# A change to a kernel

A Trainium2 kernel in raw Bass. Each change is traced through the code before it is run; then its result is given, and at the end why.

## The inputs

From the reference program:

~~~python
kernel_name = 'mk_gnn_ffn_d4_gnn_r32_24a8f5'
~~~

The reference program's inputs, by name, type and shape:

~~~text
x: float32 [3125, 256]
src: int32 [50000]
dst: int32 [50000]
edge_attr_64: float32 [50000, 64]
L0_gnn_W_fc: float32 [256, 256]
L0_gnn_W_e: float32 [64, 256]
L0_gnn_attn_h: float32 [8, 32]
L0_gnn_attn_e: float32 [8, 32]
L0_gnn_attn_t: float32 [8, 32]
L0_gnn_bias: float32 [8, 32]
L0_ffn_Wr: float32 [256, 8]
L0_ffn_br: float32 [8]
L0_ffn_W1: float32 [8, 256, 256]
L0_ffn_b1: float32 [8, 256]
L0_ffn_g1: float32 [8, 256]
L0_ffn_be1: float32 [8, 256]
L0_ffn_m1: float32 [8, 256]
L0_ffn_v1: float32 [8, 256]
L0_ffn_W2: float32 [8, 256, 256]
L0_ffn_b2: float32 [8, 256]
L0_ffn_g2: float32 [8, 256]
L0_ffn_be2: float32 [8, 256]
L0_ffn_m2: float32 [8, 256]
L0_ffn_v2: float32 [8, 256]
L0_ffn_Wo: float32 [8, 256, 256]
L0_ffn_bo: float32 [8, 256]
L1_gnn_Wq: float32 [256, 256]
L1_gnn_bq: float32 [256]
L1_gnn_Wk: float32 [256, 256]
L1_gnn_bk: float32 [256]
L1_gnn_Wv: float32 [256, 256]
L1_gnn_bv: float32 [256]
L1_gnn_Ws: float32 [256, 256]
L1_gnn_bs: float32 [256]
L1_gnn_Wl: float32 [3, 256, 256]
L1_gnn_bl: float32 [3, 256]
L1_gnn_Wr: float32 [3, 256, 256]
L1_gnn_gamma: float32 [3, 256]
L1_gnn_beta: float32 [3, 256]
L1_gnn_alpha_res: float32 []
L1_ffn_Wg: float32 [256, 8]
L1_ffn_bg: float32 [8]
L1_ffn_bias: float32 [8]
L1_ffn_W1: float32 [8, 256, 512]
L1_ffn_b1: float32 [8, 512]
L1_ffn_W2: float32 [8, 512, 256]
L1_ffn_b2: float32 [8, 256]
L2_gnn_W: float32 [256, 256]
L2_gnn_att_src: float32 [4, 64]
L2_gnn_att_dst: float32 [4, 64]
L2_gnn_bias: float32 [256]
L2_ffn_router_w: float32 [8, 256]
L2_ffn_w1: float32 [8, 256, 256]
L2_ffn_b1: float32 [8, 256]
L2_ffn_w2: float32 [8, 256, 256]
L2_ffn_b2: float32 [8, 256]
L3_gnn_W_in: float32 [256, 256]
L3_gnn_b_in: float32 [256]
L3_gnn_W_u0: float32 [320, 256]
L3_gnn_b_u0: float32 [256]
L3_gnn_W_u1: float32 [320, 256]
L3_gnn_b_u1: float32 [256]
L3_gnn_W_ro: float32 [256, 256]
L3_gnn_b_ro: float32 [256]
L3_ffn_W_fx: float32 [256, 512]
L3_ffn_b_fx: float32 [512]
L3_ffn_W_x: float32 [256, 512]
L3_ffn_b_x: float32 [512]
L3_ffn_W_slice: float32 [64, 64]
L3_ffn_b_slice: float32 [64]
L3_ffn_W_q: float32 [64, 64]
L3_ffn_W_k: float32 [64, 64]
L3_ffn_W_v: float32 [64, 64]
L3_ffn_W_out: float32 [512, 256]
L3_ffn_b_out: float32 [256]
L3_ffn_temperature: float32 [1, 8, 1, 1]
~~~

## The kernel

This version passes the check below. Parts that the changes do not touch are left out, as marked.

~~~python
from contextlib import ExitStack
import numpy as np
import concourse.bass as bass
from concourse import mybir
ALU = mybir.AluOpType
ACT = mybir.ActivationFunctionType
F32 = mybir.dt.float32
F32R = mybir.dt.float32r
BF16 = mybir.dt.bfloat16
I32 = mybir.dt.int32
U32 = mybir.dt.uint32
AX_X = mybir.AxisListType.X
ds = bass.ds
P = 128
N = 3125
NT = -(-N // P)
NP_ = NT * P
E = 50000
D = 256
KD = D // P
EA = 64
STEPS = 416
# ... lines 23 to 28 left out
ER, EC = 125, E // 125
BIG = 1.0e30
NE = 8
CH = 5
TOK = CH * P
assert STEPS >= ROWS - 1 + NT - 1 and NT % CH == 0
AC = 272
W = 16
Q = 4
ES = 57
BK = 40
LATE = (60, 69)
PUT0, PUT1, PUT2 = 24, 54, 360
CN = NT * P
CB = P * CN
LOOPS = STEPS // W
GP = Q * P
# ... lines 46 to 49 left out
class Order:
    def __init__(self, eng, sem, start=0):
        self.eng, self.sem, self.at = eng, sem, start
    def then(self, ins):
        ins.then_inc(self.sem, 1)
        self.at = self.at + 1
        return ins
    def wait(self):
        self.eng.wait_ge(self.sem, self.at)
    def link(self, ins):
        self.then(ins)
        self.wait()
class Phase:
    def __init__(self, nc):
        self.nc, self.ctx, self.sems = nc, ExitStack(), []
    def __enter__(self):
        return self
    def sem(self, name):
        s = self.nc.alloc_semaphore(name + "_" + str(self.nc.next_id()))
        self.sems.append(s)
        return s
    def sb(self, name, shape, dt):
        return self.ctx.enter_context(self.nc.sbuf_tensor(name + "_" + str(self.nc.next_id()), shape, dt))
    def ps(self, name, shape, dt=F32):
        return self.ctx.enter_context(self.nc.psum_tensor(name + "_" + str(self.nc.next_id()), shape, dt))
# ... lines 75 to 83 left out
        sb, ps, sem = ph.sb, ph.ps, ph.sem
# ... lines 85 to 97 left out
        first = sb("first", [P, NT], F32)
# ... lines 99 to 110 left out
        loaded, consts, counted, summed, done, own, stored, gown = (
            sem(x) for x in ("loaded", "consts", "counted", "summed", "done", "own", "stored", "gown"))
# ... lines 113 to 180 left out
            def _(pe):
                pe.wait_ge(counted, 1)
                nc.tensor.matmul(cnt_ps[:], ones[0:ER, :], cnt[:], start=True, stop=True).then_inc(summed, 1)
def slot_tables(nc, g):
    with Phase(nc) as ph:
        sb, ps, sem = ph.sb, ph.ps, ph.sem
# ... lines 187 to 200 left out
        turned = ps("turned", [P, 2, 512])
        loaded, own, tabbed, turn, taken, sent, sames, fr, loc_out, row_in = (sem(x) for x in (
            "loaded", "own", "tabbed", "turn", "taken", "sent", "sames", "fr", "loc_out", "row_in"))
# ... lines 204 to 206 left out
            def _(pool):
                for q in range(GROUPS):
                    nc.gpsimd.indirect_dma_start(
                        out=ids_i[:, q, :, :].rearrange("p c l -> p (c l)"), out_offset=None, in_=g.ins["ids"],
                        in_offset=bass.IndirectOffsetOnAxis(ap=g.row_b[:, q:q + 1], axis=0)).then_inc(loaded, 16)
# ... lines 212 to 287 left out
        sb, sem = ph.sb, ph.sem
        self.nc, self.g = nc, g
        self.src_i, self.dst_i, self.lo_i, self.tile_i = (sb(n, [ER, EC], I32) for n in ("src_i", "dst_i", "lo_i", "tile_i"))
        self.src, self.dst, self.lo, self.tile, self.row, self.first, self.part = (
            sb(n, [ER, EC], F32) for n in ("src", "dst", "lo", "tile", "row", "first", "part"))
        self.ends_i, self.ends = sb("ends_i", [P, 2, ROWS], I32), sb("ends", [P, 2, ROWS], F32)
        self.same = sb("same", [P, ROWS], BF16)
        self.loaded, self.own, self.cleared, self.xin, self.rows_in, self.ends_in, self.flagged, self.same_out = (
            sem(x) for x in ("loaded", "own", "cleared", "xin", "rows_in", "ends_in", "flagged", "same_out"))
# ... lines 297 to 317 left out
        src, dst, lo, tile, row, first, part = self.src, self.dst, self.lo, self.tile, self.row, self.first, self.part
# ... lines 319 to 361 left out
def node_rows(nc, g, srcs, w_drams, cols, bias, sinks, ln=False, xn=None, xt=None, relu_add=None, heads=None, puts=(0, 0), early=(), feed=None,
# ... lines 363 to 369 left out
    with Phase(nc) as ph:
        sb, ps, sem = ph.sb, ph.ps, ph.sem
# ... lines 372 to 383 left out
        w_in, own, rows_set, var_set, std_set, turned, taken, multiplied, summed, evacuated, stored = (sem(x) for x in (
# ... lines 385 to 389 left out
        weighed = sb("weighed", [P, KD, D], F32) if per_head else None
        loads = 16 * (len(w_drams) + (1 if bias is not None else 0))
        stores = [(res, table) for _, _, res, table in sinks if table is not None]
# ... lines 393 to 400 left out
        with nc.Block() as block:
            if puts[1]:
                @block.gpsimd
                def _(pool):
                    put_counts(nc, g, pool, *puts)
            elif feed is not None and feed.fetches:
                @block.gpsimd
                def _(pool):
                    feed.fetch(pool)
# ... lines 410 to 416 stand in the diff
                    sp.dma_start(w[:, s_, :, c0:c0 + wd.shape[1]], by_partition(wd)).then_inc(w_in, 16)
                for q, att in enumerate(per_head):
                    sp.dma_start(head_rows[q][:], att.partition_broadcast(P)).then_inc(head_in, 16)
                if bias is not None:
# ... lines 421 to 431 stand in the diff
                if stores:
                    sp.wait_ge(stored, 16 * len(stores) * (NT // CH))
                if pairs is not None:
                    pairs.store(sp)
                if loads:
                    sp.wait_ge(w_in, loads)
            @block.vector
            def _(dve):
# ... lines 440 to 450 left out
                def center(i):
# ... lines 452 to 456 left out
                    for j in range(CH):
                        n = i * CH + j
                        v.tensor_scalar(normal(n), srcs[0][:, n, :], mv[:, b, j, 0:1], rstd[:, b, j:j + 1],
                                        ALU.subtract, ALU.mult).then_inc(rows_set, 1)
# ... lines 461 to 596 left out
def loaded(nc, engine, row, at, n, top):
    _, values = nc.values_load_multi_w_load_instructions(
        row[0:1, ds(at, n)], engines=(engine,), min_val=0, max_val=top,
        skip_runtime_bounds_check_because="the step tables are clamped to this range where they are made")
    return values
class Ring:
    def __init__(self, nc, ph, g, name, width):
        self.nc, self.g = nc, g
        self.rows = ph.sb(f"{name}_rows", [P, W, width], F32)
        self.got = [ph.sem(f"{name}_got{b}") for b in range(Q)]
    def program(self, pool, table, used, at, kept=None):
# ... lines 608 to 617 left out
def edge_sum(nc, g, table, acc, extra, heads=0):
    X = extra.shape[2] if extra is not None else 0
    C = D + X
    with Phase(nc) as ph:
        sb, ps, sem = ph.sb, ph.ps, ph.sem
# ... lines 623 to 628 left out
        zeroed, sel_set, extra_set, msg_set, summed, added, far_set = (sem(x) for x in (
            "zeroed", "sel_set", "extra_set", "msg_set", "summed", "added", "far_set"))
# ... lines 631 to 646 left out
            def _(sp):
                for n in range(STEPS // Q if table is None else 0):
                    b = n % Q
                    if n >= Q:
                        sp.wait_ge(msg_set, n - Q + 1)
                    sp.dma_start(ring.rows[:, b * Q:(b + 1) * Q, :].rearrange("p j d -> p (j d)"), g.slot_rows[n]
                                 ).then_inc(ring.got[b], 16)
# ... lines 654 to 726 left out
        sb, ps, sem = ph.sb, ph.ps, ph.sem
# ... lines 728 to 737 left out
        sel_set, made, read, own, merged, dumped = (sem(x) for x in ("sel_set", "made", "read", "own", "merged", "dumped"))
# ... lines 739 to 741 left out
        dump = sb("dump", [ER, EC], F32) if pairs else None
# ... lines 743 to 748 left out
            def _(pool):
                if pairs:
                    nc.gpsimd.iota(dump[:].rearrange("p (b j) -> p b j", j=BK), [[0, NB], [1, BK]], (NT + 1) * CB, BK,
                                   allow_small_or_imprecise_dtypes=True).then_inc(dumped, 1)
                ring.program(pool, table, read, lambda n: n + DEEP + 1, kept)
# ... lines 754 to 874 left out
        sb, ps, sem = ph.sb, ph.ps, ph.sem
# ... lines 876 to 885 left out
        first = sb("first", [P, STEPS], F32)
# ... lines 887 to 902 left out
        sel_set, made, read, copied, weighed, summed, added = (sem(x) for x in (
            "sel_set", "made", "read", "copied", "weighed", "summed", "added"))
        turned, chained, own, lowered, raised, shrunk, flipped, far_set = (sem(x) for x in (
            "turned", "chained", "own", "lowered", "raised", "shrunk", "flipped", "far_set"))
# ... lines 907 to 925 left out
            def _(sp):
                sp.dma_start(cut[:], g.cut_slots[0:SLOTS].rearrange("(c r l) -> r c l", r=CS, l=P)).then_inc(cut_in, 16)
                for n in range(NG):
                    b = n % Q
                    if n >= Q:
                        sp.wait_ge(sel_set, n - Q + 1)
                    sp.dma_start(locs[:, b, :], g.loc_slots[n * GP:(n + 1) * GP].partition_broadcast(P)).then_inc(locs_in[b], 16)
# ... lines 933 to 993 left out
                def add(k, tile):
                    dve.wait_ge(shrunk, 2 * (k // CS) + 2)
                    dve.wait_ge(added, k)
                    dve.wait_ge(summed, k + 1)
                    to = acc[:, ds(tile, 1), 0:C].rearrange("p a c -> p (a c)")
                    v.scalar_tensor_tensor(to, to, shrink[:, k:k + 1], ps_s[:, k % 3, 0:C], ALU.mult, ALU.add).then_inc(added, 1)
# ... lines 1000 to 1141 left out
    def __init__(self, nc, ph, g):
        self.nc, self.g = nc, g
        self.rows = ph.sb("late_rows", [P, W, D], F32)
        self.got = [ph.sem(f"late_got{b}") for b in range(Q)]
        self.kept = [ph.sem(f"late_kept{b}") for b in range(Q)]
# ... lines 1147 to 1163 left out
        sb, ps, sem = ph.sb, ph.ps, ph.sem
# ... lines 1165 to 1171 left out
        lane = sb("lane", [P, NT, H], F32)
# ... lines 1173 to 1177 left out
        ready, laned, thirds, sel_set, far_set, from_set, made, chosen, parted, copied, summed, read, spread = (sem(x) for x in (
            "ready", "laned", "thirds", "sel_set", "far_set", "from_set", "made", "chosen", "parted", "copied", "summed", "read", "spread"))
        with nc.Block() as block:
            @block.gpsimd
            def _(pool):
                nc.gpsimd.iota(lane[:], [[1, NT], [0, H]], 0, 0, allow_small_or_imprecise_dtypes=True).then_inc(laned, 1)
                for n in range(gathers):
                    late.gather(pool, n)
# ... lines 1186 to 1273 left out
                def add(n):
                    both = ps_b[:, n % 2, :].rearrange("p (j c) -> p j c", c=P)
                    v.tensor_copy(second[:, n * Q:n * Q + Q, :], both[:, :, H:2 * H])
                    dve.wait_ge(parted, n + 1)
                    if n >= 2:
                        dve.wait_ge(read, n - 1)
                    v.tensor_tensor(total[:, n % 2, :, :], part[:, n % 2, :, :], both[:, :, 0:H], ALU.add).then_inc(summed, 1)
# ... lines 1281 to 1315 left out
def late_sum(nc, g, late, have, acc, extra, heads):
    X = extra.shape[2]
# ... lines 1318 to 1321 left out
    place, at = [], [0, 0]
# ... lines 1323 to 1326 left out
        sb, ps, sem = ph.sb, ph.ps, ph.sem
# ... lines 1328 to 1333 left out
        zeroed, sel_set, extra_set, msg_v, msg_p, summed, added, far_set = (sem(x) for x in (
            "zeroed", "sel_set", "extra_set", "msg_v", "msg_p", "summed", "added", "far_set"))
# ... lines 1336 to 1438 left out
        sb, ps, sem = ph.sb, ph.ps, ph.sem
# ... lines 1440 to 1446 left out
        over = sb("over", [1, 2, H, C], F32)
# ... lines 1448 to 1452 left out
        cut_in, own, laid, turned, kept, ended, lined, carried, begun, topped, back, taken = (sem(x) for x in (
            "cut_in", "own", "laid", "turned", "kept", "ended", "lined", "carried", "begun", "topped", "back", "taken"))
# ... lines 1455 to 1457 left out
                def _(pool):
                    put_counts(nc, g, pool, *puts)
            if late is not None:
                @block.gpsimd
                def _(pool):
                    for n in range(*gathers):
                        late.gather(pool, n)
# ... lines 1465 to 1547 left out
        sb, ps, sem = ph.sb, ph.ps, ph.sem
# ... lines 1549 to 1559 left out
        based, used, summed, sel_set, whole, halved, combined, rectified, turned, taken, made, split, spread, final = (sem(x) for x in (
            "based", "used", "summed", "sel_set", "whole", "halved", "combined", "rectified", "turned", "taken", "made", "split", "spread", "final"))
# ... lines 1562 to 1575 left out
            def _(pool):
                nc.gpsimd.iota(behind[:], [[-P, NT]], 0, 0, allow_small_or_imprecise_dtypes=True).then_inc(based, 1)
# ... lines 1578 to 1689 left out
        turn, loaded = ph.sem("turn"), ph.sem("loaded")
        with nc.Block() as block:
            @block.sync
            def _(sp):
                for out, in_ in loads:
                    sp.dma_start(out, in_).then_inc(loaded, 16)
                if loads:
                    sp.wait_ge(loaded, 16 * len(loads))
# ... lines 1698 to 1726 left out
    at = {k: n for n, k in enumerate(inner)}
# ... lines 1728 to 1731 left out
        sb, ps, sem = ph.sb, ph.ps, ph.sem
        hid = [sb(f"hid{l}", [P, 2, dims[l + 1] // P, TOK], F32) for l in range(L)]
        b_out = sb("b_out", [P, NE, D], F32)
# ... lines 1735 to 1737 left out
        ps_y = ps("ps_y", [P, 4, 512])
        b_in, made, shaped, made_y, added, stored, wc_in, based = (sem(x) for x in (
            "b_in", "made", "shaped", "made_y", "added", "stored", "wc_in", "based"))
        with nc.Block() as block:
            @block.sync
            def _(sp):
                sp.dma_start(b_out[:].rearrange("p e d -> p (e d)"), row_bc(b_last.rearrange("e d -> (e d)"))).then_inc(b_in, 16)
                for e in range(NE):
                    sp.wait_ge(w_in[e], 16 * (L + 1))
            @block.gpsimd
            def _(pool):
                put_counts(nc, g, pool, PUT1, PUT2)
# ... lines 1750 to 1827 left out
            def _(sp):
                for to, of in pairs:
                    sp.dma_start(to, of).then_inc(out, 16)
                sp.wait_ge(out, 16 * len(pairs))
# ... lines 1832 to 1835 left out
        sb = ph.sb
# ... lines 1837 to 1860 left out
        edge_sum(nc, g, None, tail.acc, weights, heads=8)
# ... lines 1862 to 1869 left out
def ffn0(nc, g, tail):
    with Phase(nc) as ph:
        sb = ph.sb
# ... lines 1873 to 1878 left out
        w_in = [ph.sem(f"w_in{e}") for e in range(NE)]
        node_rows(nc, g, [g.x], [(g.ins["L0_ffn_Wr"], 0, 0)], NE, g.ins["L0_ffn_br"], [(0, NE, w, None)], ln=True, xt=xt, puts=(PUT0, PUT1),
                  early=[(ws[l][:, e, :, :], by_partition(mats[l][e]), w_in[e]) for e in range(NE) for l in range(3)], feed=tail)
# ... lines 1882 to 1891 left out
        bulk(nc, steps + [("v", lambda v: v.tensor_copy(g.deg[:], tail.acc[:, :, D + 8]))], loads=[(vec[q][:], (g.ins["L0_ffn_vec1"], g.ins["L0_ffn_vec2"])[q]) for q in range(2)])
        experts(nc, g, xt, [(g.ins["L0_ffn_W1"], ACT.Relu, vec[0][:, 1, :, :], vec[0][:, 0, :, :]),
# ... lines 1894 to 1902 stand in the diff
        self.picked = sb("picked", [P, 2, CH, NE], F32)
        self.m1, self.idx = sb("m1", [P, NT], F32), sb("idx", [P, CH], F32)
        self.region = sb("region", [P, NE], F32)
# ... lines 1906 to 1916 stand in the diff
            sem(x) for x in ("rows_in", "own", "chosen", "counted", "ranked", "placed", "apart", "raised"))
    def load(self, sp):
        for to, of in zip(self.rows, self.bias_rows):
# ... lines 1920 to 1929 left out
    def pick(self, dve, i):
        v, o = self.nc.vector, self.o
        at = slice(i * CH, i * CH + CH)
        w, oh, oh2, eq, rest = self.w[:, at, :], self.oh[:, at, :], self.oh2[:, at, :], self.eq, self.rest
        wide = lambda a: a.unsqueeze(2).broadcast_to([P, CH, NE])
        across = lambda a: a.unsqueeze(1).broadcast_to([P, CH, NE])
        iota = across(self.g.lane[:, 0:NE])
        def largest(of, top, hot):
            o.link(v.tensor_reduce(top, of, AX_X, ALU.max))
            o.link(v.tensor_tensor(eq[:], of, wide(top), ALU.is_lt))
            o.link(v.scalar_tensor_tensor(eq[:], eq[:], 100.0, iota, ALU.mult, ALU.add))
            o.link(v.tensor_reduce(self.idx[:], eq[:], AX_X, ALU.min))
            o.link(v.tensor_tensor(hot, iota, wide(self.idx[:]), ALU.is_equal))
# ... lines 1943 to 1948 stand in the diff
    def count(self, pe, i, ps_n):
# ... lines 1950 to 1955 left out
    def rank(self, dve, i, ps_n):
        v, o = self.nc.vector, self.o
        at = slice(i * CH, i * CH + CH)
        dve.wait_ge(self.counted, i + 1)
        for j in range(CH):
            n = i * CH + j
            o.link(v.tensor_tensor(self.run[:, n + 1, :], self.run[:, n, :], ps_n[:, 128 + j * NE:128 + (j + 1) * NE], ALU.add))
        o.link(v.tensor_tensor(self.place[:], ps_n[:, 0:CH * NE].rearrange("p (t e) -> p t e", e=NE), self.run[:, at, :], ALU.add))
        for c, hot in enumerate((self.oh, self.oh2)):
# ... lines 1965 to 1971 stand in the diff
                for c in range(2):
                    self.nc.gpsimd.indirect_dma_start(
                        out=self.g.moe_x, out_offset=bass.IndirectOffsetOnAxis(ap=self.into[:, c, t:t + 1], axis=0),
                        in_=xn[:, t, :], in_offset=None).then_inc(self.placed, 16)
    def exponent(self, act):
        act.wait_ge(self.apart, 1)
        self.nc.scalar.activation(self.slots.w1[:], self.slots.w1[:], ACT.Exp).then_inc(self.raised, 1)
    def list_tiles(self, dve):
        v, o, w0, w1 = self.nc.vector, self.o, self.slots.w0, self.slots.w1
        v.tensor_sub(w1[:], w1[:], self.m1[:]).then_inc(self.apart, 1)
        o.link(v.tensor_sub(self.many[:], self.run[:, NT, :], self.region[:]))
        o.link(v.tensor_scalar(self.many_i[:], self.many[:], float(P - 1), None, ALU.add))
# ... lines 1984 to 2009 stand in the diff
def routed_experts(nc, g, xn, w_first, func, b1, wl, b_out, w_in, LOADS, route, skip=False):
    F = w_first.shape[2]
    M = F // P
    R = 3
    eid = route.eid
    TOP = (NE * NT + NE - 1) * P
# ... lines 2016 to 2022 stand in the diff
        ps_t = ps("ps_t", [P, R, 512])
        ps_h = ps("ps_h", [P, R, 512])
        ps_y = ps("ps_y", [P, 2, 512])
# ... lines 2026 to 2033 stand in the diff
            @block.sync
            def _(sp):
                def load(j, row):
                    sp.dma_start(xs[:, j, :], g.moe_x[ds(row, P), :]).then_inc(xs_in[j], 16)
                def load_first(j, e):
                    sp.dma_start(wf[:, j, :, :], w_first[ds(e, 1), :, :].rearrange("a (k p) c -> p (a k) c", p=P)).then_inc(wf_in[j], 16)
                es = loaded(nc, mybir.EngineType.SP, eid, 0, R, NE - 1)
# ... lines 2041 to 2043 left out
                sp.wait_ge(route.placed, 16 * 2 * NT)
                for j in range(R):
                    load(j, rows[j])
                with nc.sync.Fori(0, ES // R - 1) as i:
                    es = loaded(nc, mybir.EngineType.SP, eid, i * R + R, R, NE - 1)
# ... lines 2049 to 2054 stand in the diff
            @block.tensor
            def _(pe):
                pe.sem_inc(made, R)
                pe.sem_inc(made_y, R)
                def turn(i, j):
                    i, j = at(i, j)
                    pe.wait_ge(xs_in[j], i * 16 + 16)
                    pe.wait_ge(taken, i * R + j + 1)
# ... lines 2063 to 2065 left out
                def first(i, j):
                    i, j = at(i, j)
                    pe.wait_ge(wf_in[j], i * 16 + 16)
                    pe.wait_ge(taken, i * R + j + 1 + R)
                    pe.wait_ge(shaped, i * R + j + 1)
# ... lines 2071 to 2076 left out
                def last(i, j, e):
                    pe.wait_ge(shaped, i * R + j + 1 + R)
                    pe.wait_ge(added, i * R + j + 1 + (2, 0, 1)[j])
# ... lines 2080 to 2082 left out
                    ins.then_inc(made_y, 1)
# ... lines 2084 to 2091 left out
                pe.wait_ge(w_in, LOADS)
# ... lines 2093 to 2099 left out
            def _(act):
                a = nc.scalar
                act.sem_inc(taken, R)
                act.sem_inc(shaped, R)
                def take(i, j):
# ... lines 2105 to 2107 left out
                    a.activation(xs_t[:, j, :, :].rearrange("p k n -> p (k n)"), ps_t[:, j, 0:D], ACT.Copy).then_inc(taken, 1)
                def shape(i, j, e):
                    i, j = at(i, j)
                    act.wait_ge(made, i * R + j + 1 + R)
                    act.wait_ge(made_y, i * R + j + 1)
                    for m in range(M):
# ... lines 2114 to 2190 stand in the diff
    def __init__(self, nc, ph, g, hv, top):
        self.nc, self.g, self.hv, self.top = nc, g, hv, top
# ... lines 2193 to 2198 stand in the diff
            self.nc.gpsimd.indirect_dma_start(
                out=self.top[:, n, :], out_offset=None, in_=self.g.seg_rows,
                in_offset=bass.IndirectOffsetOnAxis(ap=self.g.seg_end[:, n:n + 1], axis=0)).then_inc(self.found[n // CH], 16)
    def finish(self, dve, i):
        dve.wait_ge(self.found[i], CH * 16)
        at = self.hv[:, i * CH:(i + 1) * CH, :]
        self.nc.vector.tensor_tensor(at, at, self.top[:, i * CH:(i + 1) * CH, :], ALU.add).then_inc(self.finished, 1)
        dve.wait_ge(self.finished, i + 1)
class EdgeRows:
    fetches = False
    def __init__(self, nc, ph, g, bias):
        self.nc, self.g, self.of = nc, g, bias
        self.acc = ph.sb("acc", [P, NT, AC], F32)
        self.bias = ph.sb("bias", [P, D], F32)
# ... lines 2213 to 2218 stand in the diff
        if i == 0:
            self.o = Order(dve, self.own)
# ... lines 2221 to 2223 left out
        at = slice(i * CH, i * CH + CH)
# ... lines 2225 to 2229 left out
        dve.sem_inc(self.finished, 1)
class LoopRows:
    fetches = False
    def __init__(self, nc, ph, g, bias):
        self.nc, self.g, self.of = nc, g, bias
        self.acc = ph.sb("acc", [P, NT, AC], F32)
        self.hw = ph.sb("hw", [P, NT, D], F32)
        self.cols = ph.sb("cols", [P, NT, 8], F32)
        self.bias = ph.sb("bias", [P, D], F32)
# ... lines 2239 to 2244 stand in the diff
            self.o = Order(dve, self.own)
            dve.wait_ge(self.bias_in, 16)
        at = slice(i * CH, i * CH + CH)
# ... lines 2248 to 2255 left out
        dve.sem_inc(self.finished, 1)
def gnn1(nc, g):
    with Phase(nc) as ph:
        sb = ph.sb
        acc = sb("acc", [P, NT, D + 1], F32)
        with Phase(nc) as p2:
            q = p2.sb("q", [P, NT, D], F32)
            with Phase(nc) as p3:
                k, own = p3.sb("k", [P, NT, D], F32), p3.sb("own", [P, NT, D], F32)
                v_ = acc[:, :, 0:D]
                node_rows(nc, g, [g.x], [(g.ins["L1_gnn_Wq"], 0, 0), (g.ins["L1_gnn_Wk"], 0, D), (g.ins["L1_gnn_Wv"], 0, 2 * D), (g.ins["L1_gnn_Ws"], 0, 3 * D)],
                          4 * D, g.ins["L1_gnn_b"], [(0, D, q, None), (D, 2 * D, k, g.tab_kv[:, 0:D]), (2 * D, 3 * D, v_, g.tab_kv[:, D:2 * D]), (3 * D, 4 * D, own, g.tab_own)],
                          ln=True, puts=(PUT2, EC))
# ... lines 2269 to 2303 left out
        mean_layers(nc, g, h, acc[:, :, 0:D], rdeg, wlr, bl)
def ffn1(nc, g, mix):
# ... lines 2306 to 2318 stand in the diff
        hw, cols, acc = tail.hw, tail.cols, tail.acc
        a_s = sb("a_s", [P, NT, 4], F32)
# ... lines 2321 to 2328 left out
        with Phase(nc) as p2:
            logits, shift, loop_e = (p2.sb(n, [P, STEPS, 4], F32) for n in ("logits", "shift", "loop_e"))
# ... lines 2331 to 2342 left out
        den, shf, has = acc[:, :, D:D + 4], acc[:, :, D + 4:D + 8], acc[:, :, D + 8:D + 9]
        end = sb("end", [P, NT, 1], F32)
# ... lines 2345 to 2353 left out
                  ("v", lambda v: v.reciprocal(den, den))])
def ffn2(nc, g, mix, tail):
# ... lines 2356 to 2368 stand in the diff
    with Phase(nc) as ph:
        sb, ps, sem = ph.sb, ph.ps, ph.sem
# ... lines 2371 to 2374 left out
        run = sb("run", [P, Q, KD, GP], F32)
        back = sb("back", [P, W, D], F32)
# ... lines 2377 to 2382 left out
        w_in, zeroed, made, turned, ran, returned, taken = (sem(x) for x in (
            "w_in", "zeroed", "made", "turned", "ran", "returned", "taken"))
        with nc.Block() as block:
# ... lines 2386 to 2397 left out
            def _(sp):
                for h in range(2):
                    sp.dma_start(w[h * EA:(h + 1) * EA, :], w_dram).then_inc(w_in, 16)
# ... lines 2401 to 2493 left out
        sb = ph.sb
# ... lines 2495 to 2503 left out
def ffn3(nc, g):
    H, G, C = 8, 64, 64
    M = H // 2
    with Phase(nc) as ph:
        sb = ph.sb
# ... lines 2509 to 2511 left out
        mix = sb("mix", [P, M, D], F32)
# ... lines 2513 to 2519 left out
    sb = ph.sb
# ... lines 2521 to 2525 left out
    node_rows(nc, g, [g.x], [], 0, None, [], ln=True, xt=xt)
    with Phase(nc) as p2:
        sb, ps, sem = p2.sb, p2.ps, p2.sem
# ... lines 2529 to 2535 left out
        clear, w_in, wx_in, small_in, turned, taken, spread, made, own, placed = (sem(x) for x in (
            "clear", "w_in", "wx_in", "small_in", "turned", "taken", "spread", "made", "own", "placed"))
# ... lines 2538 to 2550 left out
            def _(pool):
                nc.gpsimd.memset(wsl[:], 0.0).then_inc(clear, 1)
                nc.gpsimd.iota(real[:], [[1, 1]], (NT - 1) * P, 1, allow_small_or_imprecise_dtypes=True).then_inc(placed, 1)
# ... lines 2554 to 2571 left out
            def _(act):
                for k in range(KD):
                    act.wait_ge(turned, k + 1)
                    nc.scalar.activation(wx_t[:, k, :, :].rearrange("p m n -> p (m n)"), ps_w[:, k, :], ACT.Copy).then_inc(taken, 1)
# ... lines 2576 to 2646 left out
                def keep(t):
                    act.wait_ge(tmade, t + 1)
                    a.activation(wt[:, :, t * P:(t + 1) * P], ps_t[:].rearrange("p (m n) -> p m n", m=M), ACT.Copy).then_inc(ttaken, 1)
# ... lines 2650 to 2662 left out
                def add(t):
                    dve.wait_ge(lmade, t + 1)
                    if t >= 3:
                        dve.wait_ge(wset, t - 2)
                    v.tensor_tensor(flat(z[:, t % 3, :, :]), ps_l[:, t % 2, :], bz[:], ALU.add).then_inc(added, 1)
# ... lines 2668 to 2733 left out
        def _(pool):
            pool.wait_ge(b_in, 16)
            nc.gpsimd.tensor_tensor(g.x[:], g.x[:], bias[:].unsqueeze(1).broadcast_to([P, NT, D]), ALU.add)
        @block.sync
        def _(sp):
            sp.dma_start(bias[:], row_bc(g.ins["L3_ffn_b_out"])).then_inc(b_in, 16)
            for t, s_ in ((wq[:], g.ins["L3_ffn_W_q"]), (wk[:], g.ins["L3_ffn_W_k"]), (wv[:], g.ins["L3_ffn_W_v"]),
                          (wout[:], g.ins["L3_ffn_W_out"].rearrange("(h c) d -> c h d", c=C))):
                sp.dma_start(t, s_).then_inc(w_in, 16)
            sp.wait_ge(w_in, 64)
# ... lines 2744 to 2780 left out
        def _(act):
            act.wait_ge(own, 12)
            nc.scalar.activation(at[:], at[:], ACT.Exp).then_inc(own, 1)
# ... lines 2784 to 2815 left out
def slices_out(nc, g, ph, wt, mix, M):
# ... lines 2817 to 2819 left out
    with nc.Block() as block:
        @block.sync
        def _(sp):
            for i in range(NT // CH):
                sp.wait_ge(added, i * CH + CH)
                sp.dma_start(tile_rows(g.out[i * TOK:(i + 1) * TOK, :]), g.x[:, i * CH:(i + 1) * CH, :]).then_inc(stored, 16)
            sp.wait_ge(stored, 16 * (NT // CH))
        @block.tensor
        def _(pe):
            for t in range(NT):
                if t >= 8:
                    pe.wait_ge(added, t - 7)
                for m in range(M):
                    ins = nc.tensor.matmul(ps_o[:, t % 8, 0:D], wt[:, m, t * P:(t + 1) * P], mix[:, m, :], start=m == 0, stop=m == M - 1)
                ins.then_inc(made, 1)
        @block.vector
        def _(dve):
            for t in range(NT):
                dve.wait_ge(made, t + 1)
                nc.vector.tensor_tensor(g.x[:, t, :], g.x[:, t, :], ps_o[:, t % 8, 0:D], ALU.add).then_inc(added, 1)
def build(nc, ins, out):
    g = Net()
    g.ins, g.out = ins, out
    def dram(name, shape, dt=F32):
        return nc.dram_tensor(name, shape, dt, kind="Internal").ap()
    with ExitStack() as ctx:
        def sb(name, shape, dt=F32):
            return ctx.enter_context(nc.sbuf_tensor(name, shape, dt))
# ... lines 2848 to 2856 left out
        g.seg_rows = dram("seg_rows", [EP + P, D])
        g.tab_kv = dram("tab_kv", [NP_, 2 * D])
# ... lines 2859 to 2866 stand in the diff
        g.slot1 = sb("slot1", [P, STEPS])
        g.pidx = sb("pidx", [P, 1])
# ... lines 2869 to 2889 left out
        with Phase(nc) as ph:
            tail = EdgeRows(nc, ph, g, g.ins["L0_gnn_bias"])
# ... lines 2892 to 2948 left out
~~~

## The check

Each version is built for the chip and then run in the instruction-level simulator with its race detector on. The run must end, and the outputs must be finite and agree with the reference within bounds. A version can fail by a data race, a semaphore race, a deadlock, NaN or inf, wrong values, a read of memory that it has not written, or a refusal by the build. The simulator fills memory that was never written with NaN and refuses most reads of bytes that still belong to an earlier tile.

## Change 1, to the kernel above

~~~diff
--- before.py
+++ after.py
@@ -410,7 +410,7 @@
             elif route is not None:
                 @block.gpsimd
                 def _(pool):
-                    route.scatter(pool, xn)
+                    route.scatter(pool)
             @block.sync
             def _(sp):
                 for wd, s_, c0 in w_drams:
@@ -421,11 +421,15 @@
                     sp.dma_start(brow[:, 0:cols], bias.partition_broadcast(P)).then_inc(w_in, 16)
                 if feed is not None:
                     feed.load(sp)
+                for i in range(NT // CH if feed is not None and not stores else 0):
+                    feed.load_more(sp, i)
                 if route is not None:
                     route.load(sp)
                 for to, of, landed in early:
                     sp.dma_start(to, of).then_inc(landed, 16)
                 for i in range(NT // CH if stores else 0):
+                    if feed is not None:
+                        feed.load_more(sp, i)
                     sp.wait_ge(evacuated, i * CH + CH)
                     for res, table in stores:
                         sp.dma_start(tile_rows(table[i * TOK:(i + 1) * TOK, :]), res[:, i * CH:(i + 1) * CH, :]).then_inc(stored, 16)
@@ -1894,9 +1898,10 @@
                             (g.ins["L0_ffn_W2"], ACT.Relu, vec[1][:, 1, :, :], vec[1][:, 0, :, :])],
                 g.ins["L0_ffn_Wo"], g.ins["L0_ffn_bo"], w, ws, w_in)
 class Router:
-    def __init__(self, nc, ph, g, slots, w, bias_rows):
+    def __init__(self, nc, ph, g, slots, w, bias_rows, xn):
         sb, sem = ph.sb, ph.sem
-        self.nc, self.g, self.slots, self.w, self.bias_rows = nc, g, slots, w, bias_rows
+        self.nc, self.g, self.slots, self.w, self.bias_rows, self.xn = nc, g, slots, w, bias_rows, xn
+        self.numbered = sem("numbered")
         self.before, self.ones = sb("before", [P, P], F32), sb("ones", [P, P], F32)
         self.oh, self.oh2 = sb("oh", [P, NT, NE], F32), sb("oh2", [P, NT, NE], F32)
         self.eq, self.rest, self.place, self.part = (sb(n, [P, CH, NE], F32) for n in ("eq", "rest", "place", "part"))
@@ -1906,11 +1911,11 @@
         self.run = sb("run", [P, NT + 1, NE], F32)
         self.slot_f = sb("slot_f", [P, 2, NT], F32)
         self.into = sb("into", [P, 2, NT], I32)
-        self.shift, self.all = sb("shift", [P, NE], F32), sb("all", [P, NT, NE], F32)
-        self.moved = sb("moved", [P, 2, NT], F32)
         self.many_i = sb("many_i", [P, NE], I32)
         self.many, self.end = sb("many", [P, NE], F32), sb("end", [P, NE], F32)
-        self.past, self.tile = sb("past", [1, ES + 3, NE], F32), sb("tile", [1, ES + 3], F32)
+        self.past, self.tile = sb("past", [P, ES + 3, NE], F32), sb("tile", [P, ES + 3], F32)
+        self.expert, self.stop, self.over, self.dump = (sb(n, [P, ES + 3], F32) for n in ("expert", "stop", "over", "dump"))
+        self.mask, self.beyond = sb("mask", [P, ES + 3], I32), sb("beyond", [P, 1], F32)
         self.eid, self.row = sb("eid", [1, ES + 3], I32), sb("row", [1, ES + 3], I32)
         self.rows = [sb(f"row{n}", [P, NE], F32) for n in range(len(bias_rows))]
         self.rows_in, self.own, self.chosen, self.counted, self.ranked, self.placed, self.apart, self.raised = (
@@ -1943,6 +1948,7 @@
         for r in self.rows:
             o.link(v.tensor_tensor(w, w, across(r[:]), ALU.add))
         largest(w, self.m1[:, at], oh)
+        o.then(v.tensor_copy(self.xn[:, at, D + 1], self.idx[:]))
         o.link(v.scalar_tensor_tensor(rest[:], oh, -BIG, w, ALU.mult, ALU.add))
         largest(rest[:], self.slots.w1[:, at], oh2)
         v.tensor_tensor(self.picked[:, i % 2, :, :], oh, oh2, ALU.add).then_inc(self.chosen, 1)
@@ -1965,7 +1971,10 @@
             o.link(v.tensor_tensor(self.part[:], self.place[:], hot[:, at, :], ALU.mult))
             o.link(v.tensor_reduce(self.slot_f[:, c, at], self.part[:], AX_X, ALU.add))
         v.tensor_copy(self.into[:, :, at], self.slot_f[:, :, at]).then_inc(self.ranked, 1)
-    def scatter(self, pool, xn):
+    def scatter(self, pool):
+        xn = self.xn
+        self.nc.gpsimd.iota(xn[:].bitcast(I32)[:, :, D], [[P, NT]], 0, 1).then_inc(self.numbered, 1)
+        pool.wait_ge(self.numbered, 1)
         for i in range(NT // CH):
             pool.wait_ge(self.ranked, i + 1)
             for t in range(i * CH, i * CH + CH):
@@ -1984,26 +1993,33 @@
         o.link(v.tensor_scalar(self.many_i[:], self.many_i[:], 7, None, ALU.arith_shift_right))
         o.link(v.tensor_copy(self.many[:], self.many_i[:]))
         o.link(v.tensor_tensor_scan(self.end[:], self.ones[:, 0:NE], self.many[:], 0.0, ALU.mult, ALU.add))
-        o.link(v.tensor_sub(self.shift[:], self.end[:], self.many[:]))
-        o.link(v.scalar_tensor_tensor(self.shift[:], self.shift[:], float(P), self.region[:], ALU.mult, ALU.subtract))
         o.then(v.tensor_scalar(self.many[:], self.many[:], -1.0, float(NT), ALU.mult, ALU.add))
-        o.link(v.tensor_tensor(self.past[:], self.end[0:1, :].unsqueeze(1).broadcast_to([1, ES + 3, NE]),
-                               self.g.lane[0:1, 0:ES + 3].unsqueeze(2).broadcast_to([1, ES + 3, NE]), ALU.is_le))
+        over_tiles = lambda a: a.unsqueeze(1).broadcast_to([P, ES + 3, NE])
+        o.link(v.tensor_tensor(self.past[:], over_tiles(self.end[:]),
+                               self.g.lane[:, 0:ES + 3].unsqueeze(2).broadcast_to([P, ES + 3, NE]), ALU.is_le))
         o.link(v.tensor_reduce(self.tile[:], self.past[:], AX_X, ALU.add))
-        o.link(v.tensor_scalar(self.eid[:], self.tile[:], float(NE - 1), None, ALU.min))
-        o.link(v.tensor_tensor(self.past[:], self.past[:], self.many[0:1, :].unsqueeze(1).broadcast_to([1, ES + 3, NE]), ALU.mult))
+        o.then(v.tensor_scalar(self.expert[:], self.tile[:], float(NE - 1), None, ALU.min))
+        o.link(v.tensor_scalar(self.eid[:], self.tile[0:1, :], float(NE - 1), None, ALU.min))
+        o.link(v.tensor_tensor(self.past[:], self.past[:], over_tiles(self.many[:]), ALU.mult))
         o.link(v.tensor_reduce(self.tile[:], self.past[:], AX_X, ALU.add))
-        o.link(v.tensor_tensor(self.tile[:], self.tile[:], self.g.lane[0:1, 0:ES + 3], ALU.add))
-        o.link(v.tensor_scalar(self.row[:], self.tile[:], float(P), None, ALU.mult))
-        for c, hot in enumerate((self.oh, self.oh2)):
-            o.link(v.tensor_tensor(self.all[:], hot[:], self.shift[:].unsqueeze(1).broadcast_to([P, NT, NE]), ALU.mult))
-            o.link(v.tensor_reduce(self.moved[:, c, :], self.all[:], AX_X, ALU.add))
-        o.link(v.tensor_add(self.slot_f[:], self.slot_f[:], self.moved[:]))
-        o.link(v.tensor_copy(self.slots.slot[:], self.slot_f[:]))
+        o.link(v.tensor_tensor(self.tile[:], self.tile[:], self.g.lane[:, 0:ES + 3], ALU.add))
+        o.link(v.tensor_scalar(self.row[:], self.tile[0:1, :], float(P), None, ALU.mult))
         dve.wait_ge(self.raised, 1)
         o.link(v.tensor_scalar(w0[:], w1[:], 1.0, None, ALU.add))
         o.link(v.reciprocal(w0[:], w0[:]))
         o.link(v.tensor_mul(w1[:], w1[:], w0[:]))
+    def mark_ends(self, dve):
+        v, o = self.nc.vector, self.o
+        over_tiles = lambda a: a.unsqueeze(1).broadcast_to([P, ES + 3, NE])
+        o.then(v.tensor_scalar(self.beyond[:], self.g.pidx[:], float(2 * NP_), None, ALU.add))
+        o.link(v.tensor_tensor(self.past[:], over_tiles(self.g.lane[:, 0:NE]),
+                               self.expert[:].unsqueeze(2).broadcast_to([P, ES + 3, NE]), ALU.is_equal))
+        o.link(v.tensor_tensor(self.past[:], self.past[:], over_tiles(self.run[:, NT, :]), ALU.mult))
+        o.link(v.tensor_reduce(self.stop[:], self.past[:], AX_X, ALU.add))
+        o.link(v.scalar_tensor_tensor(self.stop[:], self.tile[:], -float(P), self.stop[:], ALU.mult, ALU.add))
+        o.link(v.tensor_scalar(self.over[:], self.stop[:], self.g.pidx[:], None, ALU.is_le))
+        o.then(v.tensor_scalar(self.mask[:], self.over[:], -1.0, None, ALU.add))
+        o.link(v.tensor_scalar(self.dump[:], self.over[:], self.beyond[:], None, ALU.mult))
 def last_layer(wl, b_out, w_last, b_last, landed):
     return ([(wl[:, e, :, :], by_partition(w_last[e]), landed) for e in range(NE)] +
             [(b_out[:, e, :], b_last[e].partition_broadcast(P), landed) for e in range(NE)])
@@ -2016,7 +2032,9 @@
     with Phase(nc) as ph:
         sb, ps, sem = ph.sb, ph.ps, ph.sem
         wf = sb("wf", [P, R, KD, F], F32)
-        xs = sb("xs", [P, R, D], F32)
+        xs = sb("xs", [P, R, D + 2], F32)
+        own_id, other = sb("own_id", [P, 2], I32), sb("other", [P, 2], F32)
+        into = sb("into", [P, 2 * R], I32)
         xs_t = sb("xs_t", [P, R, KD, P], F32)
         hid = sb("hid", [P, R, M, P], F32)
         y = sb("y", [P, R, D], F32)
@@ -2026,8 +2044,8 @@
         xs_in = [sem(f"xs_in{b}") for b in range(R)]
         wf_in = [sem(f"wf_in{b}") for b in range(R)]
         out = [sem(f"out{b}") for b in range(R)]
-        turned, taken, made, shaped, made_y, added, skipped = (sem(x) for x in (
-            "turned", "taken", "made", "shaped", "made_y", "added", "skipped"))
+        turned, taken, made, shaped, made_y, added, skipped, parted, aimed = (sem(x) for x in (
+            "turned", "taken", "made", "shaped", "made_y", "added", "skipped", "parted", "aimed"))
         def at(i, j):
             return (i, j) if j < R else (i + 1, j - R)
         with nc.Block() as block:
@@ -2049,6 +2067,7 @@
                     rows = loaded(nc, mybir.EngineType.SP, route.row, i * R + R, R, TOP)
                     for j in range(R):
                         sp.wait_ge(turned, i * R + j + 1)
+                        sp.wait_ge(aimed, i * R + j + 1)
                         load(j, rows[j])
                         sp.wait_ge(made, i * R + j + 1 + R)
                         load_first(j, es[j])
@@ -2114,77 +2133,101 @@
                         ins = a.activation(hid[:, j, m, :], ps_h[:, j, m * P:(m + 1) * P], func,
                                            bias=b1[:, ds(e, 1), m:m + 1].rearrange("p a c -> p (a c)"))
                     ins.then_inc(shaped, 1)
-                def keep(i, j):
-                    act.wait_ge(added, i * R + j + 1 + R)
-                    act.dma_start(g.moe_y[ds((i * R + j) * P, P), :], y[:, j, :]).then_inc(out[j], 16)
-                def body(i, before, more):
+                def body(i, more):
                     es = loaded(nc, mybir.EngineType.Activation, eid, i * R, R + 1, NE - 1)
                     for j in range(R):
                         if more or j + 2 < R:
                             take(i, j + 2)
                         if more or j + 1 < R:
                             shape(i, j + 1, es[j + 1])
-                        if j:
-                            keep(i, j - 1)
-                        elif before:
-                            keep(i - 1, R - 1)
                 act.wait_ge(w_in, LOADS)
                 take(0, 0)
                 take(0, 1)
                 shape(0, 0, loaded(nc, mybir.EngineType.Activation, eid, 0, 1, NE - 1)[0])
-                body(0, False, True)
-                with nc.scalar.Fori(1, ES // R - 1) as i:
-                    body(i, True, True)
-                body(ES // R - 1, True, False)
-                keep(ES // R - 1, R - 1)
+                with nc.scalar.Fori(0, ES // R - 1) as i:
+                    body(i, True)
+                body(ES // R - 1, False)
+            @block.gpsimd
+            def _(pool):
+                for n in range(ES):
+                    pool.wait_ge(aimed, n + 1)
+                    pool.wait_ge(added, n + 1 + R)
+                    nc.gpsimd.indirect_dma_start(
+                        out=g.back_rows, out_offset=bass.IndirectOffsetOnAxis(ap=into[:, n % (2 * R):n % (2 * R) + 1], axis=0),
+                        in_=y[:, n % R, :], in_offset=None).then_inc(out[n % R], 16)
                 for b in range(R):
-                    act.wait_ge(out[b], 16 * (ES // R))
+                    pool.wait_ge(out[b], 16 * (ES // R))
             @block.vector
             def _(dve):
                 v = nc.vector
+                def aim(n):
+                    at = n % (2 * R)
+                    dve.wait_ge(xs_in[n % R], 16 * (n // R) + 16)
+                    v.tensor_tensor(own_id[:, n % 2:n % 2 + 1], xs[:].bitcast(I32)[:, n % R, D:D + 1], route.mask[:, n:n + 1],
+                                    ALU.bitwise_and).then_inc(parted, 1)
+                    v.tensor_scalar(other[:, n % 2:n % 2 + 1], xs[:, n % R, D + 1:D + 2], route.expert[:, n:n + 1], float(NP_),
+                                    ALU.not_equal, ALU.mult).then_inc(parted, 1)
+                    dve.wait_ge(parted, 2 * n + 2)
+                    if n >= 2 * R:
+                        dve.wait_ge(out[n % R], 16 * (n // R - 1))
+                    v.scalar_tensor_tensor(into[:, at:at + 1], own_id[:, n % 2:n % 2 + 1], other[:, n % 2:n % 2 + 1], route.dump[:, n:n + 1],
+                                           ALU.add, ALU.add).then_inc(aimed, 1)
+                def add(n, e):
+                    dve.wait_ge(made_y, n + 1 + R)
+                    if n >= R:
+                        dve.wait_ge(out[n % R], 16 * (n // R))
+                    v.tensor_tensor(y[:, n % R, :], ps_y[:, n % R % 2, 0:D], b_out[:, ds(e, 1), :].rearrange("p a c -> p (a c)"),
+                                    ALU.add).then_inc(added, 1)
                 dve.sem_inc(added, R)
+                route.mark_ends(dve)
+                aim(0)
+                aim(1)
                 if skip:
-                    v.tensor_add(g.x[:], g.x[:], xn[:]).then_inc(skipped, 1)
+                    v.tensor_add(g.x[:], g.x[:], xn).then_inc(skipped, 1)
                     dve.wait_ge(skipped, 1)
                 dve.wait_ge(w_in, LOADS)
-                with nc.vector.Fori(0, ES // R) as i:
-                    es = loaded(nc, mybir.EngineType.DVE, eid, i * R, R, NE - 1)
-                    for j in range(R):
-                        dve.wait_ge(made_y, i * R + j + 1 + R)
-                        dve.wait_ge(out[j], i * 16)
-                        v.tensor_tensor(y[:, j, :], ps_y[:, j % 2, 0:D], b_out[:, ds(es[j], 1), :].rearrange("p a c -> p (a c)"),
-                                        ALU.add).then_inc(added, 1)
+                for n in range(ES):
+                    if n % R == 0:
+                        es = loaded(nc, mybir.EngineType.DVE, eid, n, R, NE - 1)
+                    if n + 2 < ES:
+                        aim(n + 2)
+                    add(n, es[n % R])
 class Slots:
     def __init__(self, ph):
         self.w0, self.w1 = ph.sb("w0", [P, NT], F32), ph.sb("w1", [P, NT], F32)
-        self.slot = ph.sb("slot", [P, 2, NT], I32)
         self.back = ph.sb("back", [P, CH, 2, D], F32)
 class Chosen:
     fetches = True
     def __init__(self, nc, ph, g, slots):
         self.nc, self.g = nc, g
-        self.w0, self.w1, self.slot, self.back = slots.w0, slots.w1, slots.slot, slots.back
+        self.w0, self.w1, self.back = slots.w0, slots.w1, slots.back
         self.found = [ph.sem(f"found{b}") for b in range(CH)]
-        self.mixed, self.finished = ph.sem("mixed"), ph.sem("finished")
+        self.weighed, self.half, self.mixed, self.finished = (ph.sem(x) for x in ("weighed", "half", "mixed", "finished"))
+    def load_chunk(self, sp, i):
+        for t in range(i * CH, i * CH + CH):
+            if t >= CH:
+                sp.wait_ge(self.mixed, t - CH + 1)
+            for c in range(2):
+                sp.dma_start(self.back[:, t % CH, c, :], self.g.back_rows[c * NP_ + t * P:c * NP_ + (t + 1) * P, :]).then_inc(self.found[t % CH], 16)
     def load(self, sp):
-        pass
+        self.load_chunk(sp, 0)
+        self.load_chunk(sp, 1)
+    def load_more(self, sp, i):
+        if i + 2 < NT // CH:
+            self.load_chunk(sp, i + 2)
     def fetch(self, pool):
         for t in range(NT):
-            if t >= CH:
-                pool.wait_ge(self.mixed, 2 * (t - CH) + 2)
-            for c in range(2):
-                self.nc.gpsimd.indirect_dma_start(
-                    out=self.back[:, t % CH, c, :], out_offset=None, in_=self.g.moe_y,
-                    in_offset=bass.IndirectOffsetOnAxis(ap=self.slot[:, c, t:t + 1], axis=0)).then_inc(self.found[t % CH], 16)
+            pool.wait_ge(self.found[t % CH], 32 * (t // CH) + 32)
+            first = self.back[:, t % CH, 0, :]
+            self.nc.gpsimd.tensor_scalar(first, first, self.w0[:, t:t + 1], None, ALU.mult).then_inc(self.weighed, 1)
+            pool.wait_ge(self.weighed, t + 1)
+            self.nc.gpsimd.tensor_tensor(self.g.x[:, t, :], self.g.x[:, t, :], first, ALU.add).then_inc(self.half, 1)
     def finish(self, dve, i):
         for t in range(i * CH, i * CH + CH):
-            dve.wait_ge(self.found[t % CH], 32 * (t // CH) + 32)
-            for c, by in enumerate((self.w0, self.w1)):
-                if c:
-                    dve.wait_ge(self.mixed, 2 * t + 1)
-                self.nc.vector.scalar_tensor_tensor(self.g.x[:, t, :], self.back[:, t % CH, c, :], by[:, t:t + 1], self.g.x[:, t, :],
-                                                    ALU.mult, ALU.add).then_inc(self.mixed, 1)
-        dve.wait_ge(self.mixed, 2 * (i * CH + CH))
+            dve.wait_ge(self.half, t + 1)
+            self.nc.vector.scalar_tensor_tensor(self.g.x[:, t, :], self.back[:, t % CH, 1, :], self.w1[:, t:t + 1], self.g.x[:, t, :],
+                                                ALU.mult, ALU.add).then_inc(self.mixed, 1)
+        dve.wait_ge(self.mixed, i * CH + CH)
         dve.sem_inc(self.finished, 1)
 class Highest:
     fetches = True
@@ -2193,6 +2236,8 @@
         self.found = [ph.sem(f"found{q}") for q in range(CH)]
         self.finished = ph.sem("finished")
     def load(self, sp):
+        pass
+    def load_more(self, sp, i):
         pass
     def fetch(self, pool):
         for n in range(NT):
@@ -2213,6 +2258,8 @@
         self.bias_in, self.own, self.finished = ph.sem("bias_in"), ph.sem("own"), ph.sem("finished")
     def load(self, sp):
         sp.dma_start(self.bias[:], row_bc(self.of)).then_inc(self.bias_in, 16)
+    def load_more(self, sp, i):
+        pass
     def finish(self, dve, i):
         v = self.nc.vector
         den = self.acc[:, :, D:D + 8]
@@ -2239,6 +2286,8 @@
         self.bias_in, self.own, self.finished = ph.sem("bias_in"), ph.sem("own"), ph.sem("finished")
     def load(self, sp):
         sp.dma_start(self.bias[:], row_bc(self.of)).then_inc(self.bias_in, 16)
+    def load_more(self, sp, i):
+        pass
     def finish(self, dve, i):
         v = self.nc.vector
         if i == 0:
@@ -2306,13 +2355,13 @@
     with Phase(nc) as ph:
         sb = ph.sb
         b1 = sb("b1", [P, NE, 4], F32)
-        xn = sb("xn", [P, NT, D], F32)
+        xn = sb("xn", [P, NT, D + 2], F32)
         w = sb("w", [P, NT, NE], F32)
         wl, b_out, w_in = sb("wl", [P, NE, 4, D], F32), sb("b_out", [P, NE, D], F32), ph.sem("w_in")
-        route = Router(nc, ph, g, mix, w, (g.ins["L1_ffn_bg"], g.ins["L1_ffn_bias"]))
+        route = Router(nc, ph, g, mix, w, (g.ins["L1_ffn_bg"], g.ins["L1_ffn_bias"]), xn)
         early = last_layer(wl, b_out, g.ins["L1_ffn_W2"], g.ins["L1_ffn_b2"], w_in) + [(b1[:], g.ins["L1_ffn_b1"], w_in)]
-        node_rows(nc, g, [g.x], [(g.ins["L1_ffn_Wg"], 0, 0)], NE, None, [(0, NE, w, None)], ln=True, xn=xn, early=early, route=route)
-        routed_experts(nc, g, xn, g.ins["L1_ffn_W1"], ACT.Relu, b1, wl, b_out, w_in, 16 * len(early), route)
+        node_rows(nc, g, [g.x], [(g.ins["L1_ffn_Wg"], 0, 0)], NE, None, [(0, NE, w, None)], ln=True, xn=xn[:, :, 0:D], early=early, route=route)
+        routed_experts(nc, g, xn[:, :, 0:D], g.ins["L1_ffn_W1"], ACT.Relu, b1, wl, b_out, w_in, 16 * len(early), route)
 def gnn2(nc, g, mix, tail):
     with Phase(nc) as ph:
         sb = ph.sb
@@ -2356,13 +2405,13 @@
     with Phase(nc) as ph:
         sb = ph.sb
         b1 = sb("b1", [P, NE, 2], F32)
-        xn = sb("xn", [P, NT, D], F32)
+        xn = sb("xn", [P, NT, D + 2], F32)
         w = sb("w", [P, NT, NE], F32)
         wl, b_out, w_in = sb("wl", [P, NE, 2, D], F32), sb("b_out", [P, NE, D], F32), ph.sem("w_in")
-        route = Router(nc, ph, g, mix, w, ())
+        route = Router(nc, ph, g, mix, w, (), xn)
         early = last_layer(wl, b_out, g.ins["L2_ffn_w2"], g.ins["L2_ffn_b2"], w_in) + [(b1[:], g.ins["L2_ffn_b1"], w_in)]
-        node_rows(nc, g, [g.x], [(g.ins["L2_ffn_router_w"], 0, 0)], NE, None, [(0, NE, w, None)], ln=True, xn=xn, early=early, route=route, feed=tail)
-        routed_experts(nc, g, xn, g.ins["L2_ffn_w1"], ACT.Gelu, b1, wl, b_out, w_in, 16 * len(early), route, skip=True)
+        node_rows(nc, g, [g.x], [(g.ins["L2_ffn_router_w"], 0, 0)], NE, None, [(0, NE, w, None)], ln=True, xn=xn[:, :, 0:D], early=early, route=route, feed=tail)
+        routed_experts(nc, g, xn[:, :, 0:D], g.ins["L2_ffn_w1"], ACT.Gelu, b1, wl, b_out, w_in, 16 * len(early), route, skip=True)
 def edge_max(nc, g, table, w_dram):
     R = 3
     HG = GP // 2
@@ -2859,8 +2908,8 @@
         g.tab_own = dram("tab_own", [NP_, D])
         g.tab8 = dram("tab8", [NP_, D + 8])
         g.slot_rows = dram("slot_rows", [STEPS // Q, P, Q * D])
-        g.moe_x = g.slot_rows.rearrange("n p (j d) -> (n p j) d", d=D)
-        g.moe_y = dram("moe_y", [ES * P, D])
+        g.moe_x = dram("moe_x", [(NE * NT + NE) * P, D + 2])
+        g.back_rows = dram("back_rows", [3 * NP_ + P, D])
         g.ident = sb("ident", [P, P])
         g.identb = sb("identb", [P, P], BF16)
         g.lane = sb("lane", [P, P])
~~~

### Trace

1. The hunks, in order.
 - node_rows: `route.scatter(pool)` loses its argument. SP gains `feed.load_more(sp, i)`, either before `route.load` or inside the store loop.
 - Router: takes `xn`, adds semaphore `numbered`. `past` and `tile` widen to P partitions; `expert, stop, over, dump, mask, beyond` are new; `shift, all, moved` go.
 - pick: copies `idx` into column D+1 of `xn`. scatter: iota writes ids into column D as int32.
 - list_tiles: slot shifting removed. `mark_ends` is new.
 - routed_experts: `xs` is D+2 wide; `own_id, other, into, parted, aimed` are new. ACT's `keep` goes, and Pool scatters `y` to `g.back_rows`. The DVE loop is unrolled over ES=57.
 - Slots/Chosen: plain SP loads of `back_rows`; Pool adds the first half, DVE the second.
 - Highest, EdgeRows, LoopRows: an empty `load_more`.
 - ffn1, ffn2: `xn` is [P, NT, D+2].
 - build: `moe_x` is its own DRAM tensor instead of a view of `slot_rows`; `back_rows` has 3*NP_+P rows.

2. Are the new columns of `xn` written before the scatter? Column D: the iota, then `pool.wait_ge(self.numbered, 1)`. Its pattern gives 128*t+p. Column D+1: `o.then(v.tensor_copy(...))`, followed by `o.link(...)`, whose wait counts both increments. That wait precedes both the next write of `idx` and `ranked`, on which Pool waits. Columns 0:D are disjoint bytes. Closed.

3. Tile arithmetic. NP_=3200 and `end` is the running total of tiles over the experts. For tile k, `tile` = k plus the sum of (25-many) over passed experts, so the row is in the region of the expert. `stop = run[NT,e] - 128*tile`, and `over` is 1 where stop <= p. `mask` is then 0, otherwise -1 (all bits). A valid row gets `into` = id, or id+3200 when the expert differs from the first choice: c=0 and c=1 of `back_rows`. An invalid row gets 6400+p, plus 0 or 3200. The largest is 9727, inside 3*3200+128=9728 rows. In bounds, even for a NaN in column D+1, where not_equal is true.

4. Row bounds of `moe_x`: 208*128 rows. TOP=207*128, plus P, is the end exactly. The largest loaded tile index is 17*3+3+2=56. With at least 50 used tiles (6400 slots), if padding tokens are routed, the row is at most 206*128. In bounds.

5. `aim` and buffers. aim(0), aim(1), then in trip n aim(n+2), add(n). At n=6, `into` slot 0 is reused after `out[0] >= 16`, the scatter of tile 0. For n=56: slot 2, `out[2] >= 16*17`, which covers tile 50. `xs` slot j is reloaded after `aimed >= i*R+j+1`, when its reads are finished through `parted`. `y` reuse: add(3) waits `out[0] >= 16`. At the end Pool waits `out[b]` 16*19, for 57 scatters. These counts agree.

6. Can aim(n+2) before add(n) deadlock? Load n+2 needs `turned` and `aimed` of tile n-1, and the earlier SP step needs `made` of tile n-2. DVE has finished aim(n-1) and add(n-1) by then, and the latter followed made_y of n-1, later than made of n-2. `turned` of n-1 is needed by that same tile's later stages. No cycle in the printed lines.

7. Chosen. `load_chunk` for t=10 waits `mixed >= 6`; DVE's finish(1) supplies that at t=5. `found[0]` at t=5 is awaited at 64. The next increments come only after `mixed`, so the two loads cannot be confused with later ones. Pool's in-place multiply is followed by `weighed`; its add by `half`; DVE then adds. In the store loop, load_more(0) needs mixed up to 10, which does not depend on the stores of chunk 0. All four printed feeds have `load_more`. Closed.

8. Do two scatters write the same dump row at once? Pool issues n and n+1 without waiting for `out[n]`. If several tail tiles are wholly beyond, each aims at 6400+p or 9600+p. The Trainium skill's DMA page says nothing orders two DMAs but the completion semaphore, so the same DRAM rows can be written by two unordered DMAs. Those rows are never read: `load_chunk` reads c*3200+..., below 6400. The values are harmless, but a detector that resolves rows could report it; this stays a possible fault.

9. What do the rows of a partial tile hold? Before, `g.moe_x = g.slot_rows.rearrange(...)`: 416*128=53248 rows that the graph layer reads as data. Now `g.moe_x = dram("moe_x", ...)`, whose printed writer is only the router's scatter, 6400 rows of 26624 if every padded token is routed. SP still loads whole blocks: `sp.dma_start(xs[:, j, :], g.moe_x[ds(row, P), :])`. An expert with, say, 800 slots has a seventh tile with 32 written rows and 96 never written in the first use (ffn1). Those are NaN in the simulator. Does masking close it? `mark_ends` fixes only addresses. The 256 data columns go through `turned`, `xs_t`, the matmuls and activations regardless.

10. How far does the NaN spread? The transpose lines are left out. If the transpose multiplies by identity in the ordinary way, NaN times zero contaminates every token column of the tile, and valid rows come out NaN. If it moves values unaltered, each NaN row stays its own column in `xs_t`, `hid` and row of `y`, then goes to a dump row. Even then NaN passes through ACT Relu and DVE adds on the way. A written filler for `moe_x` is not in the changed lines, and the old code needed none because the buffer was reused.

11. Remaining places. Space: `xn` grows 200 bytes per partition and `xs` 24, while `all` and `moved` leave; small. The unrolled DVE loop calls `loaded` 19 times for 3 values each; register reuse is not visible, so no finding. Operands: int32 bitwise_and on matching int32 operands and fp32 pointer scalars are legal for the Vector engine.

12. Weighing. The never-written rows of `moe_x` are met in the first routed layer on any schedule, unless each count is a multiple of 128 and no spare tile exists. The dump-row overlap depends on the detector's granularity and comes later. The forecast is NaN appearing in the expert computation, with some chance that the unaltered transpose and the dump rows keep it harmless.

Verdict before the run: it produces NaN or inf (chance of passing: 39 in 100).

### Result

The version produced NaN or inf.

~~~text
NonfiniteError: moe_x has 22962 nan elements, 69.53125%
~~~

## Trying a fix

Step 9 found this. 22962 is 89 rows of D + 2 = 258 elements, and 69.53125% is 89/128: one block load of `moe_x` meets 39 written rows. The rows need finite contents beforehand; a 258-wide view of the already filled `slot_rows` supplies them.

~~~diff
--- before.py
+++ after.py
@@ -2909,5 +2909,5 @@
         g.tab8 = dram("tab8", [NP_, D + 8])
         g.slot_rows = dram("slot_rows", [STEPS // Q, P, Q * D])
-        g.moe_x = dram("moe_x", [(NE * NT + NE) * P, D + 2])
+        g.moe_x = g.slot_rows.rearrange("n p k -> (n p k)")[0:(NE * NT + NE) * P * (D + 2)].rearrange("(r c) -> r c", c=D + 2)
         g.back_rows = dram("back_rows", [3 * NP_ + P, D])
         g.ident = sb("ident", [P, P])
~~~

The view takes 26624 * 258 = 6868992 of the 13631488 elements of `slot_rows`, all of which `edge_sum` has already loaded. Stale rows are therefore finite, and `mask` and `dump` send them to dump rows whatever their last two columns hold. The view starts at offset 0 with contiguous rows, as the indirect scatter needs. The remaining risk is the overlap of dump rows between unordered scatters, which the first fault may have hidden; a pass is still likelier. Chance of passing: 77 in 100.

The patched version failed with a data race.

~~~text
RaceCondition: Single-core race (core 0)
WRITE(back_rows) without proper synchronization with prior op WRITE(back_rows) that updates out1_33983 to 64, but this WRITE only waited on out1_33983 >= 48 since its last clear or decrement (25 increments before that are not counted). Both are SDMA packets (numbered per (queue, engine) ring, over the whole run, in the order their producers registered them): prior is packet #1296 on SWDGE queue 0 (qPoolDynamic) engine 1; current is packet #1298 on SWDGE queue 0 (qPoolDynamic) engine 1: same ring (engine 1), but no packet from #1296 up to (not including) #1298 carries DMB or WB, and a bit on th [cut]
[cut]
~~~

### A second try, on top of the first

The first fault is gone; another that it hid now shows. The prior write of `back_rows` raises `out1` to 64: it is the scatter of tile 10. The current write has only 48 behind it, tile 7, which `add(10)` awaited, so it belongs to tile 11 or 12. Pool awaits `aimed` and `added`, never the preceding scatter, and one ring does not order two writes. Valid rows go to distinct ids, but every masked row p goes to 6400+p or 9600+p, so two partly filled tiles meet there, as step 8 suspected. The message is cut after that. The repair tried here orders each scatter behind the one before it. A wait on Pool does that for every pair; separate dump rows would need a larger table and new arithmetic.

~~~diff
--- before.py
+++ after.py
@@ -2153,4 +2153,6 @@
                     pool.wait_ge(aimed, n + 1)
                     pool.wait_ge(added, n + 1 + R)
+                    if n:
+                        pool.wait_ge(out[(n - 1) % R], 16 * ((n - 1) // R) + 16)
                     nc.gpsimd.indirect_dma_start(
                         out=g.back_rows, out_offset=bass.IndirectOffsetOnAxis(ap=into[:, n % (2 * R):n % (2 * R) + 1], axis=0),
~~~

Before scatter n, Pool holds the full count of scatter n - 1, and by induction of all earlier ones, so no two writes of `back_rows` are unordered. Scatter n - 1 is already issued when its count is awaited, and `out[(n - 1) % R]` has no later increment in flight, so neither a deadlock nor a confused count arises. The risk left is a fault in the later code, such as `Chosen`, that neither run has reached. Chance of passing: 82 in 100.

The patched version passed the check.

The view of `slot_rows` was run without the wait and gave the race above; the wait was not run without the view, and the patched version was not run on a chip. The wait adds more order than needed: scatters with disjoint rows now go one at a time, so their overlap is given up, though only shared dump rows clash. That `slot_rows` is filled beforehand rests on left-out lines; the printed `edge_sum` shows only its read.

## Why change 1 failed

The first rule comes from the check: memory never written is NaN, and a whole-block load meets every row of it, whatever the later mask does with the results. Before the change `moe_x` was a view of `slot_rows`, which an edge phase reads as data. The spare rows still hold stale data after the repair, and the tile's mask sends their results to dump rows.

The second rule is the one step 8 takes from the Trainium skill: a DMA's write after an earlier DMA's write to the same rows is not ordered by their queue, while a wait on the earlier completion orders it. Before the change each block of `moe_y` had its own rows within a routed layer, so no two writes of one layer met.

For a chip the first fault is unclear: addresses stay in bounds, since the mask discards column D and `not_equal` yields only 0 or 1, but a NaN pattern left in HBM would enter the transpose, whose lines are left out. The dump rows are not read, so their order changes no result.

The trace in hindsight. Steps 9 and 8 decided the two faults: whole-block loads of a fresh `moe_x` that a scatter fills in part, and unordered writes to shared dump rows.

Step 12 is false in "NaN appearing in the expert computation": the message names `moe_x` itself, and its count fits a single load, so the NaN is met at SP's read. For the same reason its "some chance that the unaltered transpose and the dump rows keep it harmless" is false: the check stops before either could act.

Step 8 looked for the overlap in tail tiles wholly beyond the used slots. The second run met it much earlier, with tile 10's scatter as the prior write, where partly filled tiles of different experts are enough. The message names no row; that the shared rows are dump rows follows from step 3, by which valid rows go to distinct addresses. The step left open whether the detector would report it; it does.

The runs do not settle step 10's spread of NaN, which rests on the left-out transpose. Step 6's freedom from a cycle is supported by the patched version, which passed with one more wait on Pool.

To carry over. When a scratch tensor stops being a view of an already filled buffer and is read in whole blocks but written by scatter, count the rows nobody writes; masking the output addresses does not make the input read clean. Under this check, rows that only collect discarded results still need their writes ordered, or a separate set for each write in flight.
